# A change to a kernel

A Trainium2 kernel in raw Bass. Each change is traced through the code before it is run; then its result is given, and at the end why.

## The inputs

From the reference program:

~~~python
kernel_name = 'mk_gnn_resnorm_d1_gnn_r32_1c1727'
_drawn_inputs = setup_inputs
def setup_inputs(seed: int=0):
    np.random.seed(seed)
    _w = jnp.asarray
    def _rec_inputs():
        import jax
        import jax.numpy as jnp
        _gk = jax.random.key(seed)
        x = -0.001812 + 1 * jax.random.normal(jax.random.fold_in(_gk, 1), (3125, 32), jnp.float32)
        _s = jax.random.randint(jax.random.fold_in(_gk, 2), (25000,), 0, 3125, jnp.int32)
        _d = jax.random.randint(jax.random.fold_in(_gk, 3), (25000,), 0, 3125, jnp.int32)
        _loop = jnp.arange(3125, dtype=jnp.int32)
        src = jnp.concatenate([_s, _d, _loop])
        dst = jnp.concatenate([_d, _s, _loop])
        _o = jnp.argsort(dst, stable=True)
        src = src[_o]
        dst = dst[_o]
        edge_attr_10 = jax.random.uniform(jax.random.fold_in(_gk, 12), (53125, 10), jnp.float32, 0.0, 0.999998)
        edge_attr_3 = 0.00158508 + 0.999651 * jax.random.normal(jax.random.fold_in(_gk, 13), (53125, 3), jnp.float32)
        edge_weight = jax.random.uniform(jax.random.fold_in(_gk, 14), (53125,), jnp.float32, 0.0, 0.999997)
        return (x, src, dst, edge_attr_10, edge_attr_3, edge_weight)
    x, src, dst, edge_attr_10, edge_attr_3, edge_weight = _rec_inputs()
    def _L0_gnn_setup():
        import jax, jax.numpy as jnp
        import numpy as np
        SQRT3 = 3.0 ** 0.5
        def _mlp(emb, w1, w2):
            h = jax.nn.relu(emb @ w1 / jnp.sqrt(jnp.float32(w1.shape[0])))
            return h @ w2 / jnp.sqrt(jnp.float32(w2.shape[0]))
        key = jax.random.key(seed)
        ks = jax.random.split(key, 10)
        N, E = (10000, 5000)
        x = jax.random.normal(ks[0], (N, 32), jnp.float32)
        edge_src = jax.random.randint(ks[1], (E,), 0, N)
        edge_dst = jax.random.randint(ks[2], (E,), 0, N)
        edge_vec = jax.random.normal(ks[3], (E, 3), jnp.float32)
        emb = jax.random.uniform(ks[4], (E, 10), jnp.float32)
        norm = jax.random.uniform(ks[5], (E,), jnp.float32)
        fc1_w1 = jax.random.normal(ks[6], (10, 16), jnp.float32)
        fc1_w2 = jax.random.normal(ks[7], (16, 512), jnp.float32)
        fc2_w1 = jax.random.normal(ks[8], (10, 16), jnp.float32)
        fc2_w2 = jax.random.normal(ks[9], (16, 384), jnp.float32)
        return dict(x=x, edge_src=edge_src, edge_dst=edge_dst, edge_vec=edge_vec, emb=emb, norm=norm, num_nodes=N, fc1_w1=fc1_w1, fc1_w2=fc1_w2, fc2_w1=fc2_w1, fc2_w2=fc2_w2)
    _L0_gnn_all = _L0_gnn_setup()
    _L0_gnn_in = {k: v for k, v in _L0_gnn_all.items() if k in ('fc1_w1', 'fc1_w2', 'fc2_w1', 'fc2_w2')}
    del _L0_gnn_all
    return {'x': x, 'src': src, 'dst': dst, 'edge_attr_10': edge_attr_10, 'edge_attr_3': edge_attr_3, 'edge_weight': edge_weight, 'L0_gnn_fc1_w1': _L0_gnn_in['fc1_w1'], 'L0_gnn_fc1_w2': _L0_gnn_in['fc1_w2'], 'L0_gnn_fc2_w1': _L0_gnn_in['fc2_w1'], 'L0_gnn_fc2_w2': _L0_gnn_in['fc2_w2']}
def setup_inputs(seed=0):
    import zlib
    import numpy as np
    out = dict(_drawn_inputs(seed))
    spreads = {}
    factors = {}
    for name, (base, spread) in spreads.items():
        noise = np.random.default_rng([zlib.crc32(name.encode()), seed]).standard_normal(out[name].shape)
        drawn = base * np.exp(spread * noise) if base else spread * noise
        out[name] = jnp.asarray(drawn.astype(out[name].dtype))
    for name, factor in factors.items():
        out[name] = (out[name] * factor).astype(out[name].dtype)
    return out
~~~

## The kernel

This version passes the check below. Parts that the changes do not touch are left out, as marked.

~~~python
import math
from contextlib import ExitStack
import concourse.bass as bass
from concourse import mybir
F32 = mybir.dt.float32
BF16 = mybir.dt.bfloat16
I32 = mybir.dt.int32
ALU = mybir.AluOpType
ACT = mybir.ActivationFunctionType
AX = mybir.AxisListType
N = 3125
E = 53125
D = 32
TE = 128
T = 4
BE = TE * T
NB = -(-E // BE)
EP = NB * BE
TILES = NB * T
WIN = 42
PARTS = 3
OH = 10
P = 125
NT = N // P
OC = 40
HID = 10
SB = 12
# ... lines 28 to 38 stand in the diff
            return ctx.enter_context(nc.sbuf_tensor(name, shape, dt))
# ... lines 40 to 53 stand in the diff
        of_group = sb("of_group", [128, 4])
        of_part = sb("of_part", [128, 4])
        sum_m = sb("sum_m", [128, 4, 8])
        rep_m = sb("rep_m", [128, 4, 16, 8], BF16)
        less = [sb(f"less{n}", [128, 128], BF16) for n in range(2)]
        w_first = sb("w_first", [96, 2, 128], BF16)
# ... lines 60 to 82 stand in the diff
        e_part = sb("e_part", [SB * HID, PARTS, BE], BF16)
        fe_r = [sb(f"fe{n}", [128, T, 4, 32]) for n in range(2)]
        along_r = [sb(f"along{n}", [128, T, 3, 16]) for n in range(2)]
        f_r = [sb(f"f{n}", [128, BE]) for n in range(2)]
# ... lines 87 to 90 left out
        u_r = [sb(f"u{n}", [128, BE]) for n in range(2)]
        v_s = sb("v_s", [128, BE], BF16)
        m1 = sb("m1", [128, T, 4, 16])
        m2 = sb("m2", [128, T, 2, 16])
# ... lines 95 to 101 stand in the diff
        at = [20 * T * OC]
        def early(rows, size):
            first = at[0]
            at[0] += size
            assert at[0] <= NB * T * OC
# ... lines 107 to 120 stand in the diff
        xd = sb("xd", [128, T, D])
        dst_w = sb("dst_w", [128, T])
        eo_s = z_s[:, 0, 0:T * D].rearrange("p (t d) -> p t d", t=T)
        oh_w = z_s[:, 1:3, :].rearrange("p a e -> p (a e)")[:, 0:T * P].rearrange("p (t m) -> p t m", t=T)
# ... lines 125 to 129 left out
        ps = ctx.enter_context(nc.psum_tensor("ps", [128, 8, 512], F32))
        f_ps = ps[:, 4, :]
        s2_ps = ps[:, 5, :]
        h1_ps = ps[:, 5, :]
        rows_ps = ps[:, 4, 0:T * D].rearrange("p (t d) -> p t d", t=T)
# ... lines 135 to 147 stand in the diff
        nodes_loaded = sem("nodes_loaded")
        pool_consts = sem("pool_consts")
        zeroed = sem("zeroed")
        acc_zeroed = sem("acc_zeroed")
# ... lines 152 to 154 left out
        misfit_parts = sem("misfit_parts")
        misfit_sum = sem("misfit_sum")
# ... lines 157 to 161 left out
        x_part_ready = sem("x_part_ready")
        x_rest_ready = sem("x_rest_ready")
        x_stored = sem("x_stored")
        weights_ready = sem("weights_ready")
        place_ready = sem("place_ready")
# ... lines 167 to 172 left out
        e_loaded = sem("e_loaded")
        e_part_ready = sem("e_part_ready")
# ... lines 175 to 182 stand in the diff
        fe_copied = sem("fe_copied")
        directed = sem("directed")
        along_done = sem("along_done")
        f_turned = sem("f_turned")
        f_copied = sem("f_copied")
        h1_done = sem("h1_done")
        h2_done = sem("h2_done")
        h1_ready = sem("h1_ready")
# ... lines 191 to 198 left out
        u_ready = sem("u_ready")
        tr_done = sem("tr_done")
# ... lines 201 to 207 left out
        ohs_ready = sem("ohs_ready")
        node_done = sem("node_done")
# ... lines 210 to 224 left out
        def real(m):
            return 0 <= m < NB
        STEPS = range(-5, NB + 1)
        @block.sync
        def _(sp):
            def load_window(m):
# ... lines 231 to 238 stand in the diff
                    sp.wait_ge(h2_done, m - 2)
                for first in (0, 32, 64):
                    sp.dma_start(emb_r[m % 3][first:first + PARTS * HID], e_dram[:, m * HID:m * HID + HID, :]
                                 ).then_inc(emb_loaded[m % 3], 16)
            def load_super(q):
                rows = min(SB, NB - SB * q) * HID
                if q >= 1:
                    sp.wait_ge(e_part_ready, PARTS * q)
                sp.dma_start(e_in[0:rows], emb[SB * HID * q:SB * HID * q + rows, :]).then_inc(e_loaded, 16)
            def store_super(q):
                rows = min(SB, NB - SB * q) * HID
                sp.wait_ge(e_part_ready, PARTS * (q + 1))
                sp.dma_start(e_dram[:, SB * HID * q:SB * HID * q + rows, :].rearrange("n r e -> r n e"), e_part[0:rows]
                             ).then_inc(e_stored, 16)
            sp.dma_start(src_i[:, 0:TA], src_t[:, 0:TA]).then_inc(src_loaded, 16)
            sp.dma_start(xt_s, xp.rearrange("(p m) c -> p m c", p=P)).then_inc(xt_loaded, 16)
            load_super(0)
            sp.dma_start(bases[:], bases_row).then_inc(bases_loaded, 16)
            sp.dma_start(w1_s, w1).then_inc(weights_loaded, 16)
# ... lines 258 to 269 stand in the diff
            load_window(2)
            load_emb(1)
            load_window(3)
# ... lines 273 to 278 stand in the diff
                    sp.dma_start(xt_n[:], xt).then_inc(nodes_loaded, 16)
# ... lines 280 to 283 left out
                if i >= 6 and i % SB == 6 and i // SB + 1 < SUPERS:
# ... lines 285 to 290 stand in the diff
            sp.wait_ge(stored, 32)
        @block.gpsimd
        def _(pool):
            def gather(m, first, end):
# ... lines 295 to 328 left out
            def directions(m):
# ... lines 330 to 332 left out
                pool.wait_ge(rows_copied, m + 1)
# ... lines 334 to 338 left out
                nc.gpsimd.tensor_tensor(along_r[m % 2][:], fe[:, :, 1:4, 0:16], r, ALU.mult)
                nc.gpsimd.tensor_tensor(fe[:, :, 1:4, 16:32], fe[:, :, 0:1, 0:16].to_broadcast([128, T, 3, 16]), r,
                                        ALU.mult).then_inc(directed, 1)
            nc.gpsimd.memset(no_rows[:], 0.0).then_inc(zeroed, 1)
# ... lines 343 to 352 stand in the diff
            gather(0, 0, 2)
# ... lines 354 to 398 left out
        def _(act):
            def tanhs(k):
# ... lines 401 to 410 stand in the diff
                    act.wait_ge(g_done, m - 1)
                nc.scalar.copy(f_r[m % 2][:], f_ps).then_inc(f_copied, 1)
            def copy_u(k):
# ... lines 414 to 416 left out
                nc.scalar.copy(u_r[k % 2][:], s2_ps).then_inc(u_ready, 1)
# ... lines 418 to 423 left out
            def copy_rows(m):
                act.wait_ge(rows_done, m + 1)
                if m >= 2:
# ... lines 427 to 437 stand in the diff
            def hidden_1(m):
# ... lines 439 to 441 left out
                nc.scalar.activation(h1_r[m % 2][:], h1_ps, ACT.Relu, scale=1.0 / math.sqrt(10.0)).then_inc(h1_ready, 1)
            def hidden_2(m):
# ... lines 444 to 446 left out
                nc.scalar.activation(h2_r[m % 3][:], h2_ps, ACT.Relu, scale=1.0 / math.sqrt(10.0)).then_inc(h2_ready, 1)
            def part_of_emb(q, n):
# ... lines 449 to 455 left out
                nc.scalar.copy(e_part[0:rows, n, :], (e_in if n == 0 else e_rest)[0:rows]).then_inc(e_part_ready, 1)
            def later_emb(i):
                if i >= 3 and i % SB == 3 and i // SB + 1 < SUPERS:
# ... lines 459 to 467 stand in the diff
            nc.scalar.activation(nrm_t[:, 0:TA], n2_t[:, 0:TA], ACT.Sqrt).then_inc(norm_ready, 1)
            for n in range(PARTS):
                if n == 0:
# ... lines 471 to 477 stand in the diff
            act.dma_start(e_dram[:, 0:SB * HID, :].rearrange("n r e -> r n e"), e_part[0:SB * HID]).then_inc(e_stored, 16)
# ... lines 479 to 481 left out
            for first in (0, 32, 64):
                act.dma_start(emb_r[0][first:first + PARTS * HID], e_dram[:, 0:HID, :]).then_inc(emb_loaded[0], 16)
            for i in STEPS:
# ... lines 485 to 494 left out
                if real(i + 3):
# ... lines 496 to 501 stand in the diff
                    part_of_v(i, 2)
                if real(i - 3):
                    tanhs(i - 3)
                if real(i - 1):
# ... lines 506 to 522 stand in the diff
                nc.scalar.activation(sq[:, first:end, :], yn[:, first:end, :], ACT.Square).then_inc(squared, 1)
            act.wait_ge(var_ready, 1)
            nc.scalar.activation(st[:, 2, :], st[:, 1, :], ACT.Sqrt).then_inc(std_ready, 1)
            first, end = HALVES[1]
            act.wait_ge(y_ready, 2)
            act.dma_start(out.rearrange("(p m) d -> p m d", p=P)[:, first:end, :], yn[0:P, first:end, :]).then_inc(stored, 16)
        @block.vector
        def _(dve):
            setup = [0]
            def link(ins):
# ... lines 533 to 545 stand in the diff
                    dve.wait_ge(vect_loaded, 16 if first == 0 else 32)
                    return nc.vector.tensor_tensor(r4[:, part, 1:4], vt[:, part], vt[:, part], ALU.mult)
                if step == 1:
                    return nc.vector.tensor_reduce(n2_t[:, part], r4[:, part, 1:4], AX.X, ALU.add)
                if step == 2:
                    dve.wait_ge(norm_ready, 1 if first == 0 else 2)
# ... lines 552 to 560 left out
                return nc.vector.tensor_tensor(r4[:, part, 1:4], vt[:, part],
                                               inv_t[:, part].unsqueeze(2).to_broadcast([128, end - first, 3]), ALU.mult)
            nc.vector.memset(warm[:], 1.0).then_inc(warm_set, 1)
# ... lines 564 to 593 stand in the diff
            dve.wait_ge(misfit_sum, 1)
            nc.vector.tensor_copy(misfits[:], ps[0:1, 7, 0:1]).then_inc(misfits_ready, 1)
            link(nc.vector.tensor_tensor(w1_s, w1_s, w_first[:], ALU.subtract))
            link(nc.vector.tensor_copy(w1_mid, w1_s))
            nc.vector.tensor_copy(w_first[32:64], w1_mid[32:64]).then_inc(weights_ready, 1)
            nc.vector.tensor_tensor(w_first[64:96], w1_s[64:96], w1_mid[64:96], ALU.subtract).then_inc(weights_ready, 1)
# ... lines 600 to 606 stand in the diff
            link(nc.vector.tensor_reduce(of_group[:], ident[:].rearrange("p (g c) -> p g c", g=4), AX.X, ALU.add))
            link(nc.vector.tensor_reduce(of_part[:], ident[:].rearrange("p (g n c) -> p n g c", g=4, n=4), AX.XY, ALU.add))
            nc.vector.tensor_scalar(less[1][:], ident[:], of_part[:, 2:3], -1.0, ALU.mult, ALU.mult).then_inc(rep_step, 1)
# ... lines 610 to 612 left out
            nc.vector.tensor_scalar(less[0][:], ident[:], of_part[:, 1:2], -1.0, ALU.mult, ALU.mult).then_inc(rep_step, 1)
            for g in range(4):
                link(nc.vector.tensor_scalar(sel_g[:, g, :], sel_w[:], of_group[:, g:g + 1], of_part[:, 0:1], ALU.mult, ALU.mult))
                nc.vector.tensor_copy(rep_m[:, g], sel_g[:, g, :].unsqueeze(1).to_broadcast([128, 16, 8])).then_inc(rep_step, 1)
            def late_constants():
# ... lines 618 to 623 stand in the diff
                dve.wait_ge(g_done, m + 1)
                dve.wait_ge(h1_ready, m + 1)
                nc.vector.tensor_tensor(p_s[:], ps[:, 0:4, :], h1_r[m % 2][:].unsqueeze(1).to_broadcast([128, 4, BE]),
                                        ALU.mult).then_inc(p_done, 1)
# ... lines 628 to 631 left out
            def accumulate(k, base):
                dve.wait_ge(node_done, k + 1)
                if k == 0:
                    dve.wait_ge(acc_zeroed, 1)
# ... lines 636 to 677 left out
            for i in STEPS:
# ... lines 679 to 684 left out
                if real(i - 5):
                    base = base_of(i - 5)
# ... lines 687 to 692 left out
                if real(i - 4):
# ... lines 694 to 701 stand in the diff
                    if i == at_step:
# ... lines 703 to 717 left out
            base = base_of(a)
# ... lines 719 to 722 left out
            base = base_of(b)
# ... lines 724 to 727 left out
            for k in (c, d):
                base = base_of(k)
# ... lines 730 to 735 stand in the diff
                    nc.vector.tensor_copy(dst_w[:], dst_f[:, bass.ds(i * T, T)]).then_inc(fb_step, 1)
                    nc.vector.tensor_copy(eo_s, eo_all[:, bass.ds(i, 1), :, 8:OC].rearrange("p b t d -> p (b t) d")
                                          ).then_inc(fb_step, 1)
                    dve.wait_ge(fb_step, i * (2 + 2 * NT) + 3)
                    dve.sem_inc(fb_turn, 1)
                    with dve.Fori(0, NT) as m:
                        nc.vector.tensor_tensor(oh_w, iota[:].unsqueeze(1).to_broadcast([128, T, P]),
                                                dst_w[:].unsqueeze(2).to_broadcast([128, T, P]), ALU.is_equal).then_inc(fb_oh, 1)
                        dve.wait_ge(fb_oh, i * NT + m + 1)
                        nc.vector.tensor_scalar(dst_w[:], dst_w[:], -float(P), None, ALU.add).then_inc(fb_step, 1)
                        dve.wait_ge(fb_mm, i * NT + m + 1)
# ... lines 747 to 771 left out
            nc.vector.tensor_scalar(st[:, 1, :], st[:, 5, :], 1.0 / D, EPS, ALU.mult, ALU.add).then_inc(var_ready, 1)
# ... lines 773 to 778 left out
            for first, end in HALVES:
                nc.vector.tensor_tensor(yn[:, first:end, :], yn[:, first:end, :],
                                        st[:, 3, first:end].unsqueeze(2).to_broadcast([128, end - first, D]),
# ... lines 782 to 801 stand in the diff
                last.then_inc(f_turned, 1)
            def sum_1(m):
# ... lines 804 to 809 left out
                for g in range(4):
                    last = nc.tensor.matmul(v_ps[32 * g:32 * g + 32], sum_m[:].rearrange("p n c -> p (n c)"), p_s[:, g, :],
                                            start=True, stop=True)
                last.then_inc(s1_step, 1)
# ... lines 814 to 816 left out
            def sum_2(k):
                pe.wait_ge(z_done, k + 1)
                if k == 0:
# ... lines 820 to 825 stand in the diff
                last.then_inc(s2_done, 1)
# ... lines 827 to 837 stand in the diff
                pe.wait_ge(p_done, min(k + 2, NB))
                pe.wait_ge(v_step, 3 * k + 3)
                for g in range(4):
                    last = nc.tensor.matmul(ps[:, g, :], rep_m[32 * g:32 * g + 32, g].rearrange("p j c -> p (j c)"), v_s[32 * g:32 * g + 32],
                                            start=True, stop=True)
                last.then_inc(rep_done, 1)
            def rows(m):
                pe.wait_ge(window_loaded[m % 3], 16 * (m // 3 + 1))
                pe.wait_ge(oht_copied, m + 1)
                if m == 1:
                    pe.wait_ge(rows_copied, 1)
# ... lines 849 to 857 stand in the diff
                bank = 0 if k == NB - 1 else 7
# ... lines 859 to 862 left out
                for t in range(T):
                    last = nc.tensor.transpose(ps[:, bank, TE * t:TE * t + TE], u_r[k % 2][:, TE * t:TE * t + TE], ident[:])
                last.then_inc(tr_done, 1)
# ... lines 866 to 875 left out
            def first_layer(m):
                pe.wait_ge(f_copied, m + 1)
                if m >= 2:
                    pe.wait_ge(z_done, m - 1)
                for g in range(4):
                    last = nc.tensor.matmul(ps[:, g, :], w_f[32 * g:32 * g + 32], f_r[m % 2][32 * g:32 * g + 32],
                                            start=True, stop=True)
                last.then_inc(g_done, 1)
# ... lines 884 to 890 stand in the diff
            def nodes_themselves():
                pe.wait_ge(nodes_loaded, 16)
                for h in range(2):
                    for g in range(4):
                        nc.tensor.matmul(ps[32 * g:32 * g + 32, 2 + h, 0:CHUNK // 2], centre[32 * g:32 * g + 32],
# ... lines 896 to 902 stand in the diff
                    hidden_2(i)
                if real(i):
# ... lines 905 to 910 stand in the diff
                    misfits_of_all()
# ... lines 912 to 918 left out
                    less_part(i, 0)
# ... lines 920 to 926 stand in the diff
                    sum_2(i - 1)
# ... lines 928 to 941 left out
            with pe.If(flag):
                with pe.Fori(0, NB) as i:
                    with pe.Fori(0, NT) as m:
                        pe.wait_ge(fb_oh, i * NT + m + 1)
                        for t in range(T):
                            last = nc.tensor.matmul(ps[0:D, 0, 0:P], eo_s[:, t, :], oh_w[:, t, :],
# ... lines 948 to 952 left out
            for h in range(2):
                for g in range(4):
                    first = g * CHUNK + h * CHUNK // 2
                    last = nc.tensor.matmul(ps[32 * g:32 * g + 32, 2 + h, 0:CHUNK // 2], centre[:],
                                            acc[:, first:first + CHUNK // 2], start=False, stop=True)
            last.then_inc(nodes_summed, 1)
def kernel(x, src, dst, edge_attr_10, edge_attr_3, edge_weight,
# ... lines 960 to 974 left out
    xp = np.concatenate([s, v[:, :, 0], v[:, :, 1], v[:, :, 2]], axis=1)
    src_p, dst_p = padded(src, 0), padded(dst, dst[-1])
    vec_p, wgt_p = padded(edge_attr_3, 1.0), padded(edge_weight, 0.0)
    base = dst_p[::BE]
    w1 = np.zeros((3, 32, 2, 128), w11.dtype)
    w1[:, 0:PARTS * HID, 0] = np.tile(np.repeat(w11, 8, axis=1), (PARTS, 1))
    w1[:, 0:PARTS * HID, 1] = np.tile(np.repeat(w21, 8, axis=1), (PARTS, 1))
    kinds = w12.reshape(16, 4, 16, 8).transpose(1, 2, 0, 3).reshape(4, 16, 128)
    w2a = np.zeros((4, 2, 16, 2, 128), w12.dtype)
# ... lines 984 to 987 left out
    w2b = np.zeros((128, 2, 4, 8), w22.dtype)
    for n, kind in enumerate((2, 0, 4)):
        w2b[:, 0, n], w2b[:, 1, n] = second[kind], second[kind + 1]
# ... lines 991 to 997 stand in the diff
    for name, a in given.items():
        a = np.ascontiguousarray(a)
# ... lines 1000 to 1005 left out
~~~

## The check

Each version is built for the chip and then run in the instruction-level simulator with its race detector on. The run must end, and the outputs must be finite and agree with the reference within bounds. A version can fail by a data race, a semaphore race, a deadlock, NaN or inf, wrong values, a read of memory that it has not written, or a refusal by the build. The simulator fills memory that was never written with NaN and refuses most reads of bytes that still belong to an earlier tile.

## Change 1, to the kernel above

~~~diff
--- before.py
+++ after.py
@@ -28,11 +28,13 @@
 SUPERS = -(-NB // SB)
 CHUNK = 32 * NT
 CA = 16
+CB = 4
+KP = 5
 TA = CA * T
 HALVES = ((0, 13), (13, NT))
 SQRT3 = math.sqrt(3.0)
 EPS = 1e-5
-def program(nc, xp, xt, src_t, dst_t, base_t, bases_row, emb, vec_t, wgt, w1, w2a, w2b, out):
+def program(nc, xp, xt, src_t, dst_t, dst_rows, base_col, bases_row, emb, vec_t, wgt, w1, w2a, w2b, out):
     ctx = ExitStack()
     with ctx:
         def sb(name, shape, dt=F32):
@@ -40,14 +42,17 @@
         def sem(name):
             return ctx.enter_context(nc.semaphore(name))
         ident = sb("ident", [128, 128])
-        ident_h = sb("ident_h", [128, 128], BF16)
         ones = sb("ones", [128, 1])
         warm = sb("warm", [128, 1])
         warmed = sb("warmed", [128, 1])
         iota_i = sb("iota_i", [128, P], I32)
         iota = sb("iota", [128, P])
-        rank_i = sb("rank_i", [128, WIN], I32)
-        rank = sb("rank", [128, WIN], BF16)
+        rank_i = sb("rank_i", [KP, WIN, PARTS], I32)
+        rank = sb("rank", [KP, WIN, PARTS])
+        rank_c = sb("rank_c", [KP, WIN, PARTS])
+        rank_high = sb("rank_high", [KP, WIN, PARTS], BF16)
+        spread_s = sb("spread_s", [KP, WIN, PARTS])
+        spread = sb("spread", [KP, WIN, PARTS], BF16)
         strip_sum = sb("strip_sum", [128, D])
         sel_w = sb("sel_w", [128, 8])
         sel_g = sb("sel_g", [128, 4, 8])
@@ -60,23 +65,24 @@
         w_f = sb("w_f", [128, 128])
         w_z = sb("w_z", [128, 2, D])
         no_rows = sb("no_rows", [WIN, PARTS, D], BF16)
+        place_r = [sb(f"place{n}", [KP, CB * BE], BF16) for n in range(3)]
         src_i = sb("src_i", [128, TILES], I32)
         dst_i = sb("dst_i", [128, TILES], I32)
         dst_f = sb("dst_f", [128, TILES])
-        base_i = sb("base_i", [128, NB], I32)
-        base_f = sb("base_f", [128, NB])
+        base_i = sb("base_i", [NB, 1], I32)
+        base_f = sb("base_f", [NB, 1])
         bases = sb("bases", [1, NB], I32)
-        place = sb("place", [128, TILES], BF16)
         wgt_s = sb("wgt_s", [128, TILES])
         r4 = sb("r4", [128, TILES, 4])
         ext = sb("ext", [128, 1])
         misfits = sb("misfits", [1, 1], I32)
         e_dram = nc.dram_tensor("e_dram", (PARTS, NB * HID, BE), BF16, kind="Internal").ap()
-        x_dram = nc.dram_tensor("x_dram", (PARTS, N + WIN, D), BF16, kind="Internal").ap()
+        x_dram = nc.dram_tensor("x_dram", (N + WIN, PARTS, D), BF16, kind="Internal").ap()
+        place_dram = nc.dram_tensor("place_dram", (KP, NB * BE), BF16, kind="Internal").ap()
         xs_r = [sb(f"xs{n}", [128, T, D]) for n in range(4)]
-        window_r = [sb(f"window{n}", [WIN, PARTS, D], BF16) for n in range(3)]
-        oh_r = [sb(f"oh{n}", [128, T, WIN], BF16) for n in range(OH)]
-        oht_r = [sb(f"oht{n}", [WIN, BE], BF16) for n in range(2)]
+        window_r = [sb(f"window{n}", [WIN * PARTS, D], BF16) for n in range(3)]
+        ohs_r = [sb(f"ohs{n}", [128, T, WIN]) for n in range(OH)]
+        oht_r = [sb(f"oht{n}", [WIN * PARTS, BE], BF16) for n in range(2)]
         emb_r = [sb(f"emb{n}", [96, BE], BF16) for n in range(3)]
         e_in = sb("e_in", [SB * HID, BE])
         e_rest = sb("e_rest", [SB * HID, BE])
@@ -95,7 +101,6 @@
         gsc = sb("gsc", [128, T, 16])
         m4 = sb("m4", [128, T, 3, 8])
         m5_r = [sb(f"m5_{n}", [128, T, 3, 8]) for n in range(2)]
-        ohs_r = [sb(f"ohs{n}", [128, T, WIN]) for n in range(2)]
         acc = sb("acc", [128, 4 * CHUNK])
         eo_all = sb("eo_all", [128, NB, T, OC])
         late = eo_all[:].rearrange("p b t c -> p (b t c)")
@@ -107,14 +112,17 @@
             return late[0:rows, first:first + size]
         xt_s = early(P, NT * D).rearrange("p (m c) -> p m c", m=NT)
         x_rest = early(P, NT * D).rearrange("p (m c) -> p m c", m=NT)
-        x_part = early(P, PARTS * NT * D // 2).bitcast(BF16).rearrange("p (n m c) -> p n m c", n=PARTS, m=NT)
+        x_part = early(P, PARTS * NT * D // 2).bitcast(BF16).rearrange("p (m n c) -> p m n c", n=PARTS, m=NT)
         vt = early(128, 3 * TILES).rearrange("p (e k) -> p e k", k=3)
         n2_t = early(128, TILES)
         nrm_t = early(128, TILES)
         inv_t = early(128, TILES)
         tmp_t = early(128, TILES)
-        place_f = early(128, TILES)
-        bad = early(128, TILES)
+        dst_row_i = early(NB, BE).bitcast(I32)
+        place_f = early(NB, BE)
+        place_sq = early(NB, BE)
+        bad = early(NB, BE)
+        place_part = early(NB, KP * BE // 2).bitcast(BF16).rearrange("p (n e) -> p n e", n=KP)
         w1_s = early(96, 2 * 128).rearrange("p (n c) -> p n c", n=2)
         w1_mid = early(96, 128).bitcast(BF16).rearrange("p (n c) -> p n c", n=2)
         w2a_s = early(128, 2 * 128).rearrange("p (n c) -> p n c", n=2)
@@ -135,13 +143,19 @@
         h2_ps = ps[:, 6, :]
         v_ps = ps[:, 7, :]
         node_ps = ps[:, 6, 0:WIN]
-        oht_ps = ps[0:WIN, 6, :].bitcast(BF16)[:, 0:BE]
+        oht_ps = ps[0:WIN * PARTS, 6, :]
+        ohs_ps = ps[:, 4, T * D:T * D + T * WIN].rearrange("p (t m) -> p t m", t=T)
         turned_ps = ps[:, 7, :]
         last_ps = ps[:, 0, :]
         src_loaded = sem("src_loaded")
         xt_loaded = sem("xt_loaded")
         vect_loaded = sem("vect_loaded")
         dst_loaded = sem("dst_loaded")
+        dst_rows_loaded = sem("dst_rows_loaded")
+        place_loaded = [sem(f"place_loaded{n}") for n in range(3)]
+        place_stored = sem("place_stored")
+        place_step = sem("place_step")
+        spread_ready = sem("spread_ready")
         bases_loaded = sem("bases_loaded")
         weights_loaded = sem("weights_loaded")
         wgt_loaded = sem("wgt_loaded")
@@ -175,8 +189,8 @@
         e_rest_ready = sem("e_rest_ready")
         e_stored = sem("e_stored")
         emb_zeroed = sem("emb_zeroed")
-        oh_made = sem("oh_made")
-        oht_turned = sem("oht_turned")
+        oht_spread = sem("oht_spread")
+        ohs_spread = sem("ohs_spread")
         oht_copied = sem("oht_copied")
         rows_done = sem("rows_done")
         rows_copied = sem("rows_copied")
@@ -231,8 +245,13 @@
                 if m >= 3:
                     sp.wait_ge(rows_done, m - 2)
                 base = sp.value_load(bases[0:1, m:m + 1], min_val=0, max_val=N - 1)
-                sp.dma_start(window_r[m % 3][:], x_dram[:, bass.ds(base, WIN), :].rearrange("n m c -> m n c")
+                sp.dma_start(window_r[m % 3][:], x_dram[bass.ds(base, WIN), :, :].rearrange("m n c -> (m n) c")
                              ).then_inc(window_loaded[m % 3], 16)
+            def load_places(q):
+                if q >= 3:
+                    sp.wait_ge(ohs_spread, CB * (q - 2))
+                    sp.wait_ge(oht_spread, CB * (q - 2))
+                sp.dma_start(place_r[q % 3][:], place_dram[:, q * CB * BE:(q + 1) * CB * BE]).then_inc(place_loaded[q % 3], 16)
             def load_emb(m):
                 sp.wait_ge(e_stored, 16 * (m // SB + 1))
                 if m >= 3:
@@ -258,12 +277,15 @@
             sp.dma_start(w2a_s, w2a).then_inc(weights_loaded, 16)
             sp.dma_start(w_z[:].rearrange("p n c -> p (n c)"), w2b).then_inc(weights_loaded, 16)
             sp.wait_ge(zeroed, 1)
-            sp.dma_start(x_dram[:, N:N + WIN, :].rearrange("n m c -> m n c"), no_rows[:]).then_inc(x_stored, 16)
-            for n in range(PARTS):
-                sp.wait_ge(x_part_ready, n + 1)
-                sp.dma_start(x_dram[n, 0:N, :].rearrange("(p m) c -> p m c", p=P), x_part[:, n, :, :]).then_inc(x_stored, 16)
+            sp.dma_start(x_dram[N:N + WIN, :, :], no_rows[:]).then_inc(x_stored, 16)
+            sp.wait_ge(place_step, 4)
+            sp.dma_start(place_dram.rearrange("n (b e) -> b n e", b=NB), place_part).then_inc(place_stored, 16)
+            sp.wait_ge(place_stored, 16)
+            load_places(0)
+            sp.wait_ge(x_part_ready, PARTS)
+            sp.dma_start(x_dram[0:N, :, :].rearrange("(p m) n c -> p m n c", p=P), x_part).then_inc(x_stored, 16)
             sp.wait_ge(bases_loaded, 16)
-            sp.wait_ge(x_stored, 64)
+            sp.wait_ge(x_stored, 32)
             load_window(0)
             load_window(1)
             sp.wait_ge(emb_zeroed, 3)
@@ -273,6 +295,8 @@
             sp.dma_start(vt[:, TA:TILES, :], vec_t[:, TA:TILES, :]).then_inc(vect_loaded, 16)
             sp.dma_start(src_i[:, TA:TILES], src_t[:, TA:TILES]).then_inc(src_loaded, 16)
             load_emb(2)
+            load_places(1)
+            load_places(2)
             sp.dma_start(wgt_s[:], wgt).then_inc(wgt_loaded, 16)
             for i in STEPS:
                 if i == 3:
@@ -285,6 +309,8 @@
                     store_super(i // SB + 1)
                 if real(i + 3) and i + 3 >= 3:
                     load_emb(i + 3)
+                if i >= 0 and i % CB == 0 and CB * (i // CB + 3) < NB:
+                    load_places(i // CB + 3)
             sp.wait_ge(y_ready, 1)
             first, end = HALVES[0]
             sp.dma_start(out.rearrange("(p m) d -> p m d", p=P)[:, first:end, :], yn[0:P, first:end, :]).then_inc(stored, 16)
@@ -343,10 +369,11 @@
             nc.gpsimd.memset(ones[:], 1.0).then_inc(pool_consts, 1)
             nc.gpsimd.memset(ident[:], 0.0).then_inc(pool_consts, 1)
             nc.gpsimd.iota(iota_i[:], pattern=[[1, P]], base=0, channel_multiplier=0).then_inc(pool_consts, 1)
-            nc.gpsimd.iota(rank_i[:], pattern=[[1, WIN]], base=0, channel_multiplier=0).then_inc(pool_consts, 1)
+            nc.gpsimd.iota(rank_i[:], pattern=[[1, WIN], [0, PARTS]], base=0, channel_multiplier=0).then_inc(pool_consts, 1)
             pool.wait_ge(pool_consts, 4)
             nc.gpsimd.affine_select(out=ident[:], in_=ident[:], compare_op=ALU.not_equal, fill=1.0, base=0,
                                     pattern=[[-1, 128]], channel_multiplier=1).then_inc(pool_consts, 1)
+            nc.gpsimd.memset(place_part[:, 3:KP, :], 1.0).then_inc(place_step, 1)
             for n in range(3):
                 nc.gpsimd.memset(emb_r[n][:], 0.0).then_inc(emb_zeroed, 1)
             pool.wait_ge(src_loaded, 16)
@@ -401,10 +428,10 @@
                 act.wait_ge(gsc_done, k + 1)
                 nc.scalar.activation(eo_all[:, k, :, 0:16], gsc[:], ACT.Tanh).then_inc(tanh_done, 1)
             def copy_oht(m):
-                act.wait_ge(oht_turned, m + 1)
+                act.wait_ge(oht_spread, m + 1)
                 if m >= 2:
                     act.wait_ge(rows_done, m - 1)
-                nc.scalar.copy(oht_r[m % 2][:], oht_ps).then_inc(oht_copied, 1)
+                nc.scalar.activation(oht_r[m % 2][:], oht_ps, ACT.Relu).then_inc(oht_copied, 1)
             def copy_f(m):
                 act.wait_ge(f_turned, m + 1)
                 if m >= 2:
@@ -427,11 +454,13 @@
                     act.wait_ge(f_turned, m - 1)
                 nc.scalar.copy(fe_r[m % 2][:, :, :, 8:16], rows_ps.rearrange("p t (g u) -> p t g u", u=8)
                                ).then_inc(rows_copied, 1)
-            def copy_one_hot(k):
-                act.wait_ge(oh_made, k + 1)
-                if k >= 2:
-                    act.wait_ge(node_done, k - 1)
-                nc.scalar.copy(ohs_r[k % 2][:], oh_r[k % OH][:]).then_inc(ohs_ready, 1)
+            def copy_one_hot(m):
+                act.wait_ge(ohs_spread, m + 1)
+                if m >= 1:
+                    act.wait_ge(rows_done, m)
+                if m >= OH:
+                    act.wait_ge(node_done, m - OH + 1)
+                nc.scalar.activation(ohs_r[m % OH][:], ohs_ps, ACT.Relu).then_inc(ohs_ready, 1)
             def part_of_v(m, n):
                 act.wait_ge(s1_step, 3 * m + n + 1)
                 nc.scalar.copy(v_s[:], v_ps).then_inc(v_step, 1)
@@ -459,9 +488,10 @@
                     part_of_emb(i // SB + 1, 0)
                 if i >= 4 and i % SB == 4 and i // SB + 1 < SUPERS:
                     part_of_emb(i // SB + 1, 1)
+            act.dma_start(dst_row_i, dst_rows).then_inc(dst_rows_loaded, 16)
+            act.dma_start(base_i[:], base_col).then_inc(dst_rows_loaded, 16)
             act.dma_start(vt[:, 0:TA, :], vec_t[:, 0:TA, :]).then_inc(vect_loaded, 16)
             act.dma_start(dst_i[:], dst_t).then_inc(dst_loaded, 16)
-            act.dma_start(base_i[:], base_t).then_inc(dst_loaded, 16)
             act.wait_ge(warm_set, 1)
             nc.scalar.activation(warmed[:], warm[:], ACT.Sqrt)
             act.wait_ge(n2_ready, 1)
@@ -471,7 +501,7 @@
                     act.wait_ge(xt_loaded, 16)
                 else:
                     act.wait_ge(x_rest_ready, n)
-                nc.scalar.copy(x_part[:, n, :, :], xt_s if n == 0 else x_rest).then_inc(x_part_ready, 1)
+                nc.scalar.copy(x_part[:, :, n, :], xt_s if n == 0 else x_rest).then_inc(x_part_ready, 1)
                 if n < 2:
                     part_of_emb(0, n)
             act.wait_ge(e_part_ready, PARTS)
@@ -496,6 +526,8 @@
                     copy_rows(i + 3)
                 if real(i + 3) and i >= 2:
                     copy_sources(i + 3)
+                if real(i + 4):
+                    copy_one_hot(i + 4)
                 if real(i + 4) and i + 4 >= 1:
                     copy_oht(i + 4)
                 if real(i):
@@ -506,17 +538,12 @@
                     copy_u(i - 1)
                 if real(i + 2):
                     copy_f(i + 2)
-                if real(i - 4):
-                    copy_one_hot(i - 4)
                 later_emb(i)
                 if i == 2:
                     act.wait_ge(n2_ready, 2)
                     nc.scalar.activation(nrm_t[:, TA:TILES], n2_t[:, TA:TILES], ACT.Sqrt).then_inc(norm_ready, 1)
-            copy_one_hot(NB - 3)
             tanhs(NB - 2)
-            copy_one_hot(NB - 2)
             tanhs(NB - 1)
-            copy_one_hot(NB - 1)
             nc.scalar.activation(warmed[:], warm[:], ACT.Sqrt)
             for n, (first, end) in enumerate(HALVES):
                 act.wait_ge(nodes_turned, n + 1)
@@ -533,13 +560,9 @@
                 setup[0] += 1
                 ins.then_inc(setup_step, 1)
                 dve.wait_ge(setup_step, setup[0])
-            def one_hot(m):
-                nc.vector.tensor_tensor(oh_r[m % OH][:], rank[:].unsqueeze(1).to_broadcast([128, T, WIN]),
-                                        place[:, T * m:T * m + T].unsqueeze(2).to_broadcast([128, T, WIN]),
-                                        ALU.is_equal).then_inc(oh_made, 1)
             def rest_of_x(n):
                 dve.wait_ge(x_part_ready, n + 1)
-                nc.vector.tensor_tensor(x_rest, xt_s if n == 0 else x_rest, x_part[:, n, :, :], ALU.subtract).then_inc(x_rest_ready, 1)
+                nc.vector.tensor_tensor(x_rest, xt_s if n == 0 else x_rest, x_part[:, :, n, :], ALU.subtract).then_inc(x_rest_ready, 1)
             def directions(step, first, end):
                 part = slice(first, end)
                 if step == 0:
@@ -564,30 +587,40 @@
             nc.vector.memset(r4[:, :, 0:1], 1.0).then_inc(setup_step, 1)
             setup[0] += 1
             dve.wait_ge(pool_consts, 5)
-            link(nc.vector.tensor_copy(ident_h[:], ident[:]))
             link(nc.vector.tensor_copy(rank[:], rank_i[:]))
-            nc.vector.memset(acc[:], 0.0).then_inc(acc_zeroed, 1)
+            link(nc.vector.tensor_tensor(rank_c[:], rank[:], rank[:], ALU.mult))
+            link(nc.vector.tensor_scalar(rank_c[:], rank_c[:], -1.0, 1.0, ALU.mult, ALU.add))
+            link(nc.vector.tensor_copy(rank_high[:], rank_c[:]))
+            link(nc.vector.tensor_tensor(rank_c[:], rank_c[:], rank_high[:], ALU.subtract))
+            link(nc.vector.tensor_scalar(spread_s[:], rank[:], ident[0:KP, 0:1], 2.0, ALU.mult, ALU.mult))
+            for row in (1, 2):
+                link(nc.vector.tensor_scalar(spread_s[:], spread_s[:], ident[0:KP, row:row + 1], None, ALU.subtract))
+            link(nc.vector.scalar_tensor_tensor(out=spread_s[:], in0=rank_high[:], scalar=ident[0:KP, 3:4], in1=spread_s[:],
+                                                op0=ALU.mult, op1=ALU.add))
+            link(nc.vector.scalar_tensor_tensor(out=spread_s[:], in0=rank_c[:], scalar=ident[0:KP, 4:5], in1=spread_s[:],
+                                                op0=ALU.mult, op1=ALU.add))
+            nc.vector.tensor_copy(spread[:], spread_s[:]).then_inc(spread_ready, 1)
+            dve.wait_ge(dst_rows_loaded, 32)
+            link(nc.vector.tensor_copy(place_f, dst_row_i))
+            link(nc.vector.tensor_copy(base_f[:], base_i[:]))
+            link(nc.vector.tensor_scalar(place_f, place_f, base_f[:], None, ALU.subtract))
+            nc.vector.tensor_copy(place_part[:, 0, :], place_f).then_inc(place_step, 1)
+            link(nc.vector.tensor_tensor(place_sq, place_f, place_f, ALU.mult))
+            nc.vector.tensor_copy(place_part[:, 1, :], place_sq).then_inc(place_step, 1)
+            dve.wait_ge(place_step, 3)
+            nc.vector.tensor_tensor(place_part[:, 2, :], place_sq, place_part[:, 1, :], ALU.subtract).then_inc(place_step, 1)
             link(directions(0, 0, TA))
             directions(1, 0, TA).then_inc(n2_ready, 1)
             for step in range(2, 7):
                 link(directions(step, 0, TA))
             directions(7, 0, TA).then_inc(r4_ready, 1)
             rest_of_x(0)
-            dve.wait_ge(dst_loaded, 32)
-            link(nc.vector.tensor_copy(dst_f[:], dst_i[:]))
-            link(nc.vector.tensor_copy(base_f[:], base_i[:]))
             dve.wait_ge(x_rest_ready, 1)
             rest_of_x(1)
-            link(nc.vector.tensor_tensor(place_f.rearrange("p (b t) -> p b t", t=T), dst_f[:].rearrange("p (b t) -> p b t", t=T),
-                                         base_f[:].unsqueeze(2).to_broadcast([128, NB, T]), ALU.subtract))
-            nc.vector.tensor_copy(place[:], place_f).then_inc(place_ready, 1)
-            dve.wait_ge(place_ready, 1)
-            one_hot(0)
-            one_hot(1)
-            one_hot(2)
+            nc.vector.memset(acc[:], 0.0).then_inc(acc_zeroed, 1)
             link(nc.vector.tensor_scalar(bad, place_f, float(WIN), None, ALU.is_ge))
             link(nc.vector.scalar_tensor_tensor(out=bad, in0=place_f, scalar=0.0, in1=bad, op0=ALU.is_lt, op1=ALU.add))
-            nc.vector.tensor_reduce(ext[:], bad, AX.X, ALU.add).then_inc(misfit_parts, 1)
+            nc.vector.tensor_reduce(ext[0:NB], bad, AX.X, ALU.add).then_inc(misfit_parts, 1)
             c1, c2 = 0.25 / math.sqrt(32.0), 1.0 / 16.0
             dve.wait_ge(weights_loaded, 48)
             link(nc.vector.tensor_copy(w_first[:], w1_s))
@@ -600,7 +633,6 @@
             link(nc.vector.tensor_scalar(w_f[:], w2a_s[:, 1, :], c1 * SQRT3, None, ALU.mult))
             nc.vector.scalar_tensor_tensor(out=w_f[:], in0=w2a_s[:, 0, :], scalar=c1, in1=w_f[:], op0=ALU.mult,
                                            op1=ALU.add).then_inc(weights_ready, 1)
-            one_hot(3)
             link(nc.vector.tensor_reduce(sel_w[:], ident[:].rearrange("p (j c) -> p c j", j=16), AX.X, ALU.add))
             link(nc.vector.memset(sum_m[:, 3:4, :], 0.0))
             nc.vector.tensor_copy(sum_m[:, 0:3, :], sel_w[:].unsqueeze(1).to_broadcast([128, 3, 8])).then_inc(consts_ready, 1)
@@ -618,6 +650,8 @@
                 link(nc.vector.tensor_scalar(w_z[:], w_z[:], c2, None, ALU.mult))
                 nc.vector.tensor_scalar(w_z[:, 0, 16:24], w_z[:, 0, 16:24], SQRT3, None, ALU.mult).then_inc(weights_ready, 1)
                 nc.vector.tensor_copy(iota[:], iota_i[:]).then_inc(consts_ready, 1)
+                dve.wait_ge(dst_loaded, 16)
+                nc.vector.tensor_copy(dst_f[:], dst_i[:]).then_inc(place_ready, 1)
                 link(nc.vector.tensor_reduce(strip_sum[:], ident[:].rearrange("p (g c) -> p c g", g=4), AX.X, ALU.add))
                 nc.vector.tensor_scalar(centre[:], strip_sum[:], -1.0 / D, None, ALU.add).then_inc(consts_ready, 1)
             def products(m):
@@ -694,8 +728,6 @@
                     outputs(i - 4)
                 if real(i + 2):
                     sum_along(i + 2)
-                if real(i + 5) and i + 5 >= 4:
-                    one_hot(i + 5)
                 if i == 0:
                     late_constants()
                 for step, at_step in enumerate((0, 1, 3, 4, 5, 6, 7, 8)):
@@ -730,6 +762,7 @@
                 accumulate(k, base)
             with dve.If(flag):
                 dve.wait_ge(acc_done, NB)
+                dve.wait_ge(place_ready, 1)
                 nc.vector.memset(acc[:], 0.0).then_inc(fb_step, 1)
                 dve.wait_ge(fb_step, 1)
                 with dve.Fori(0, NB) as i:
@@ -782,20 +815,38 @@
                                         ALU.mult).then_inc(y_ready, 1)
         @block.tensor
         def _(pe):
-            def turn_one_hot(m):
-                pe.wait_ge(oh_made, m + 1)
+            def spread_places(m):
+                pe.wait_ge(place_loaded[(m // CB) % 3], 16 * (m // (3 * CB) + 1))
+                if m == 0:
+                    pe.wait_ge(spread_ready, 1)
                 if m >= 1:
                     pe.wait_ge(oht_copied, m)
                 if m >= 4:
                     pe.wait_ge(h2_ready, m - 3)
                 if m >= 9:
                     pe.wait_ge(acc_done, m - 8)
+                first = m % CB * BE
+                nc.tensor.matmul(oht_ps, spread[:].rearrange("p m n -> p (m n)"), place_r[(m // CB) % 3][:, first:first + BE],
+                                 start=True, stop=True).then_inc(oht_spread, 1)
+            def spread_edges(m):
+                pe.wait_ge(place_loaded[(m // CB) % 3], 16 * (m // (3 * CB) + 1))
+                if m == 0:
+                    pe.wait_ge(spread_ready, 1)
+                if m >= 1:
+                    pe.wait_ge(ohs_ready, m)
+                if m >= 2:
+                    pe.wait_ge(rows_copied, m - 1)
+                if m >= 3:
+                    pe.wait_ge(f_copied, m - 2)
+                first = m % CB * BE
                 for t in range(T):
-                    last = nc.tensor.transpose(oht_ps[:, TE * t:TE * t + TE], oh_r[m % OH][:, t, :], ident_h[:])
-                last.then_inc(oht_turned, 1)
+                    last = nc.tensor.matmul(ohs_ps[:, t, :], place_r[(m // CB) % 3][:, first + TE * t:first + TE * t + TE],
+                                            spread[:, :, 0], start=True, stop=True)
+                last.then_inc(ohs_spread, 1)
             def turn_features(m):
                 pe.wait_ge(along_done, m + 1)
                 pe.wait_ge(rows_copied, min(m + 2, NB))
+                pe.wait_ge(ohs_ready, min(m + 3, NB))
                 for t in range(T):
                     last = nc.tensor.transpose(f_ps[:, TE * t:TE * t + TE],
                                                fe_r[m % 2][:, t].rearrange("p g c -> p (g c)"), ident[:])
@@ -820,6 +871,8 @@
                     pe.wait_ge(weights_ready, 4)
                     pe.wait_ge(consts_ready, 3)
                 pe.wait_ge(h1_ready, min(k + 3, NB))
+                if k + 2 >= NB:
+                    pe.wait_ge(u_ready, k)
                 for g in range(4):
                     last = nc.tensor.matmul(s2_ps[32 * g:32 * g + 32], w_z[:, min(g, 1), :], z_s[:, g, :],
                                             start=True, stop=True)
@@ -827,11 +880,10 @@
             def over_nodes(k):
                 pe.wait_ge(eo_done, k + 1)
                 if k + 6 > NB:
-                    pe.wait_ge(ohs_ready, k + 1)
                     pe.wait_ge(acc_done, k)
                 pe.wait_ge(h2_ready, min(k + 6, NB))
                 for t in range(T):
-                    last = nc.tensor.matmul(node_ps[32 * t:32 * t + 32], eo_all[:, k, t, 8:OC], ohs_r[k % 2][:, t, :],
+                    last = nc.tensor.matmul(node_ps[32 * t:32 * t + 32], eo_all[:, k, t, 8:OC], ohs_r[k % OH][:, t, :],
                                             start=True, stop=True)
                 last.then_inc(node_done, 1)
             def repeat(k):
@@ -849,9 +901,8 @@
                 if m >= 2:
                     pe.wait_ge(f_copied, m - 1)
                 for t in range(T):
-                    for n in range(PARTS):
-                        last = nc.tensor.matmul(rows_ps[:, t, :], oht_r[m % 2][:, TE * t:TE * t + TE],
-                                                window_r[m % 3][:, n, :], start=(n == 0), stop=(n == PARTS - 1))
+                    last = nc.tensor.matmul(rows_ps[:, t, :], oht_r[m % 2][:, TE * t:TE * t + TE], window_r[m % 3][:],
+                                            start=True, stop=True)
                 last.then_inc(rows_done, 1)
             def turn(k):
                 pe.wait_ge(u_ready, k + 1)
@@ -884,7 +935,7 @@
             def misfits_of_all():
                 pe.wait_ge(pool_consts, 5)
                 pe.wait_ge(misfit_parts, 1)
-                nc.tensor.matmul(ps[0:1, 7, 0:1], ext[:], ones[:], start=True, stop=True).then_inc(misfit_sum, 1)
+                nc.tensor.matmul(ps[0:1, 7, 0:1], ext[0:NB], ones[0:NB], start=True, stop=True).then_inc(misfit_sum, 1)
             def keep_warm(n):
                 for _ in range(n):
                     nc.tensor.matmul(ps[:, 1, 0:128], ident[:], ident[:], start=True, stop=True)
@@ -896,7 +947,7 @@
                                          xt_n[32 * g:32 * g + 32, h * CHUNK // 2:(h + 1) * CHUNK // 2], start=True, stop=False)
             for i in STEPS:
                 if i == -4:
-                    turn_one_hot(0)
+                    spread_places(0)
                 if real(i - 1):
                     repeat(i - 1)
                 if real(i):
@@ -905,6 +956,8 @@
                     sum_1(i)
                 if real(i - 5):
                     over_nodes(i - 5)
+                if real(i + 4):
+                    spread_edges(i + 4)
                 if real(i + 3):
                     rows(i + 3)
                 if i == -4:
@@ -920,7 +973,7 @@
                 if real(i + 1):
                     first_layer(i + 1)
                 if real(i + 4) and i + 4 >= 1:
-                    turn_one_hot(i + 4)
+                    spread_places(i + 4)
                 if real(i):
                     less_part(i, 1)
                 if real(i - 1):
@@ -991,7 +1044,7 @@
     xt = np.zeros((4 * CHUNK, D), x.dtype)
     xt[0:N] = x
     given = {"xp": xp, "xt": xt.reshape(4, CHUNK, D).swapaxes(1, 2).reshape(128, CHUNK), "src_t": by_tile(src_p), "dst_t": by_tile(dst_p),
-             "base_t": np.repeat(base[None], 128, axis=0), "bases_row": base[None],
+             "dst_rows": dst_p.reshape(NB, BE), "base_col": base[:, None], "bases_row": base[None],
              "emb": padded(edge_attr_10, 0.0).reshape(NB, BE, HID).swapaxes(1, 2).reshape(NB * HID, BE), "vec_t": by_tile(vec_p), "wgt": by_tile(wgt_p),
              "w1": w1.reshape(96, 2, 128), "w2a": w2a.reshape(128, 2, 128), "w2b": w2b.reshape(128, 64)}
     arrays, args = {}, {}
~~~

### Trace

1. Hunks in order.
 - CB=4 and KP=5 are added, and `program` takes `dst_rows` and `base_col`.
 - `ident_h`, `place` and `oh_r` go. `rank_c`, `rank_high`, `spread*`, `place_r[3]` and `place_dram` arrive. `x_dram` becomes (N+WIN, 3, D), `window_r` [126,32], `oht_r` [126,512], and `ohs_r` gets ten slots.
 - Early space gains `dst_row_i`, `place_sq` and `place_part`, and `place_f` and `bad` are reshaped.
 - PSUM: `oht_ps` is fp32 bank 6, and `ohs_ps` is bank 4 columns 128..295.
 - Sync: `load_places`, a single x store, and a wait of 32 on `x_stored`. Pool: a memset of ones.
 - Scalar: `copy_one_hot(i+4)` with Relu, and `copy_oht` with Relu. Vector: builds `spread` and `place_part`, loses `one_hot`, moves the zeroing of `acc` and the `dst_f` copy.
 - Tensor: `spread_places`, `spread_edges`, single-pass `rows`, new waits in `turn_features` and `sum_2`, one wait less in `over_nodes`.

2. Constants. NB = ceil(53125/512) = 104, so there are 26 place loads. WIN*PARTS = 126 ≤ 128. Printed early allocations: 800+800+1200+1248+4*416+4*512+1280+256+128+256 = 9680 words. From 3200 this reaches 12880, under 16640 words. SBUF growth is about 14 KiB per partition (`place_r` 12288 B, `ohs_r`/`oh_r` +2016 B). The whole total cannot be formed; with the large visible buffers (`eo_all` 66560 B, `acc` 12800 B) it likely stays below about 208 KiB.

3. Does the arithmetic make a one-hot? `rank` holds m in all three parts, since the iota pattern is `[[1, WIN], [0, PARTS]]`. Row 0 of `spread` is 2m. Rows 1 and 2 are -1 through the two `ALU.subtract` ops. Row 3 is the high bf16 half of 1-m², and row 4 its rest. `place_part` holds p, high(p²), rest(p²), 1, 1. The sum is 1-(m-p)². Relu gives 1 at m=p and 0 elsewhere, distance 1 giving exactly 0.

4. Is it exact in bf16? 2m ≤ 82 and p ≤ 41 fit 8 bits. 1681 and -1680 split into a high part plus an integer rest of at most 4. Products are accumulated in fp32 (the Trainium skill, TensorE page). Exact for places inside the window; others are counted by `bad`, as before.

5. Layout. `oht_ps` partition is 3m+n from "p m n -> p (m n)", and `window_r` partition is 3m+n from "m n c -> (m n) c". Contracting 126 rows adds the three parts of x, which the former n loop did. The x store matches `x_part` as p m n c. The highest window ends at 3124+42 = 3166, inside 3167 rows.

6. Setup semaphores. `place_step` gets one from Pool and three from Vector. Vector waits for 3 before its own last increment, so all of the memset and the first two copies are needed. Sync waits for 4 before the store, then `place_stored` 16 before `load_places(0)`. `dst_rows_loaded` 32 is the total of both loads, and `x_stored` 32 that of both stores. In-place steps on `rank_c` and `spread_s` each go through `link`. `pool_consts` 5 covers `rank_i` and `ident`.

7. Could setup deadlock? Sync now stops at `place_step` 4 before the x store. Vector reaches it after `dst_rows_loaded`, whose loads are the first Scalar instructions; Pool's memset stands before its `src_loaded` wait. Neither needs an x store. `rest_of_x(1)` still waits `x_part_ready` 2, after Scalar's part 1, whose own wait is `x_rest_ready` 1. No cycle among the printed waits.

8. Place ring. For q≥3 Sync waits for both spread counts ≥ 4(q-2), the end of block group q-3. At i=0, q=3 waits for 4, reached at tensor step -1 by `spread_edges(3)` and `spread_places(3)`. At i=88, q=25 waits for 92. Block 100 needs slot 25%3=1 with 16*(100//12+1)=144, the ninth load of that slot (q=1,4,...,25). The counts agree. Before the loop, `load_window(3)` holds Sync until rows(0), but rows(0) needs only place slot 0; slot 1 is first read for block 4 at step 0.

9. Bank 4. Step i runs `spread_edges(i+4)`, `rows(i+3)`, then `turn_features(i+2)`, the order its `rows_copied` wait implies. Does Scalar ever read while one of them writes?
 - Step -4: edges(0). Scalar copies with no `rows_done` wait.
 - Step -3: edges(1) waits `ohs_ready` 1. rows(0) follows. `copy_one_hot(1)` waits `rows_done` 1, and `copy_rows(0)` waits it too.
 - Step -2: edges(2) waits `ohs_ready` 2 and `rows_copied` 1. After rows(1), features(0) waits `rows_copied` 2 and `ohs_ready` 3.
 - Step -1: edges(3) waits `f_copied` 1.
 - Step 50: edges(54) waits `ohs_ready` 54, `rows_copied` 53, `f_copied` 52. features(52) waits `rows_copied` 54 and `ohs_ready` 55.
 - Step 99: edges(103), rows(102), features(101) with `ohs_ready` min(104,104). rows(103) at step 100 therefore follows the last one-hot copy.
 Writer against reader is closed at each trip. Data survive start=True elsewhere in the bank, since it clears bits and not data (the Trainium skill, PSUM page), and nothing accumulates in bank 4 now.

10. Does the new order create a cycle? Scalar step i: `copy_rows(i+3)` then `copy_one_hot(i+4)`, both wanting `rows_done` i+4. Tensor reaches rows(i+3) after waits on Scalar's step i-1 copies only. The node wait for m=i+4≥10 is `node_done` i-5, issued at step i-1. It is satisfiable.

11. `over_nodes` lost `ohs_ready`. For k=i-5, tensor has already waited for `ohs_ready` i+3 in the previous step's edges; the last blocks follow the wait of 104. Slot reuse: block m overwrites m-10 and waits `node_done` m-9. Closed.

12. Bank 6. `spread_places(m)` waits `oht_copied` m, `h2_ready` m-3 and `acc_done` m-8, the same as the former transposes. At step 50, m=54: h2(50) copied, accumulation 45 done. The output is wider but in the same bank. `oht_r` reuse waits `rows_done` m-1. `hidden_2`'s own waits are left out.

13. Removed waits. `oh_made` ordered tensor after Vector, and the old tail `ohs_ready` ordered it after `copy_u`. The latter matters to bank 5: `sum_2(103)` against `copy_u(102)`. The new `if k + 2 >= NB: pe.wait_ge(u_ready, k)` asks for 103, which closes it; k=102 asks for 102. Other bank 7 and bank 5 waits lie in omitted lines. Printed `repeat` has `p_done` and `v_step`, and `first_layer` has `z_done`, so these did not rest on `oh_made`.

14. Operands. Matmuls have K=5 bf16 starting at partition 0, M=126 with N=512 in one bank, or M=128 with N=42. The misfit matmul has K=104 on both sides. Pool touches only SBUF. The fallback's `dst_f` is guarded by `place_ready` 1 from `late_constants`, and `acc` zeroing by `acc_zeroed`. Early bytes reused by `eo_all` from block 20 come long after `place_stored`, `place_loaded` and the spread counts have chained to Scalar.

15. Weighing. No fault was followed to the end. The riskiest access is the sharing of bank 4 by edges, rows and features; `pe.wait_ge(ohs_ready, min(m + 3, NB))` together with `act.wait_ge(rows_done, m)` and the `rows_copied` and `f_copied` waits of step 9 closes it. What remains is a lost transitive order in omitted lines. The forecast is a pass.

Verdict before the run: it passes the check (chance of passing: 82 in 100).

### Result

The version passed the check. It also gave the right result on a Trainium2 chip.

## Why change 1 passed

A near version failed with a data race:

~~~text
PsumBankConflict: PSUM bank conflict (core 0): PE WRITE(ps) and the earlier Activation READ(ps) both use PSUM bank 5, partitions 0-31, and nothing orders them: the earlier instruction is Activation instruction #1276 and engine PE is only synchronized with Activation instructions through #1274.
Prior Instruction I-11401 : ACT TensorCopy wait:S[tr_done]>=101 out=[dt.float32@u0_set:[[512, 128], [1, 512]]] in=[dt.float32@ps_set+2560:[[4096, 128], [1, 512]]]  update:S[u_ready]++1
[cut]
~~~

From that version to this one:

~~~diff
--- before.py
+++ after.py
@@ -872,4 +872,6 @@
                     pe.wait_ge(consts_ready, 3)
                 pe.wait_ge(h1_ready, min(k + 3, NB))
+                if k + 2 >= NB:
+                    pe.wait_ge(u_ready, k)
                 for g in range(4):
                     last = nc.tensor.matmul(s2_ps[32 * g:32 * g + 32], w_z[:, min(g, 1), :], z_s[:, g, :],
~~~

The weak point is PSUM bank 5, which `s2_ps` and `h1_ps` share. Tensor's `sum_2(k)` may overwrite it only after Scalar's `copy_u(k-1)` has read it.

Through most of the run `pe.wait_ge(h1_ready, min(k + 3, NB))` supplies fresh waits on Scalar. It stops advancing at 104, already asked for at k=101, so it says nothing new for k=102 and 103.

In the kernel before the change the tail had another order. `over_nodes(99)` in step 104 waited for `ohs_ready` 100. Scalar made that increment in step 103 at `copy_one_hot(i - 4)`, behind `copy_u(102)`. The change moves the one-hot copies to `i + 4` and drops that wait, so the order disappears.

The near version lacks only `if k + 2 >= NB: pe.wait_ge(u_ready, k)`. Its message names a Scalar copy from bank 5 into `u0` after `tr_done` 101, with Tensor synchronized only through #1274 and the copy at #1276. That is likely `copy_u(102)` against the matmuls of `sum_2(103)`; the message does not name the Tensor instruction. With the line, k=103 asks for `u_ready` 103 and k=102 for 102.

The rule is on the PSUM page and in the message: two engines on one bank and quadrant need an order between them. On a chip the near version was not run.

The trace in hindsight. The forecast was right. Step 13 decided it: it found the order lost with the old tail `ohs_ready` wait and the line that restores it.

Step 10 is false in "after waits on Scalar's step i-1 copies only". From i=5, `over_nodes(i-5)` stands before `rows(i+3)` and waits for `h2_ready` i+1. That is the copy of `hidden_2(i)`, whose matmul Tensor issues in step i itself. The absence of a deadlock therefore also rests on the Scalar order in left-out lines, and the run settles it.

Step 13's "these did not rest on `oh_made`" also leaned on left-out waits; the pass settles it in the simulator. The other counts, 12880 words, 144, 92 and `ohs_ready` 104 among them, recount correctly.

To carry over. When a copy on one engine moves earlier in the pipeline and its wait is dropped, list which other reads that wait ordered in the last steps, where `min(..., NB)` waits no longer advance, and check each shared PSUM bank there.
